# A change to a kernel

A Trainium2 kernel in raw Bass. Each change is traced through the code before it is run; then its result is given, and at the end why.

## The inputs

From the reference program:

~~~python
kernel_name = 'mk_hybrid_d2_jaxref_r8_2926e0'
~~~

The reference program's inputs, by name, type and shape:

~~~text
L0_attn_a_x: float32 [1, 2048, 128]
L0_attn_a_w_qkv: float32 [384, 128]
L0_attn_a_w_out: float32 [128, 128]
L0_attn_a_q_norm_w: float32 [8]
L0_attn_a_k_norm_w: float32 [8]
L0_attn_b_W_qk: float32 [128, 256]
L0_attn_b_b_qk: float32 [256]
L0_attn_b_W_v: float32 [128, 256]
L0_attn_b_b_v: float32 [256]
L0_attn_b_W_g: float32 [128, 256]
L0_attn_b_b_g: float32 [256]
L0_attn_b_W_o: float32 [256, 128]
L0_attn_b_b_o: float32 [128]
L0_ffn_Win: float32 [128, 64]
L0_ffn_bin_: float32 [64]
L0_ffn_W1: float32 [64, 16]
L0_ffn_b1: float32 [64, 16]
L0_ffn_W2: float32 [64, 16]
L0_ffn_b2: float32 [64]
L0_ffn_Wout: float32 [64, 128]
L0_ffn_bout: float32 [128]
L1_attn_a_W_qkv: float32 [384, 128]
L1_attn_a_W_out: float32 [128, 128]
L1_attn_b_time_decay: float32 [128]
L1_attn_b_time_first: float32 [128]
L1_attn_b_time_mix_k: float32 [1, 1, 128]
L1_attn_b_time_mix_v: float32 [1, 1, 128]
L1_attn_b_time_mix_r: float32 [1, 1, 128]
L1_attn_b_Wk: float32 [128, 128]
L1_attn_b_Wv: float32 [128, 128]
L1_attn_b_Wr: float32 [128, 128]
L1_attn_b_Wo: float32 [128, 128]
L1_ffn_ln1_w: float32 [128]
L1_ffn_ln1_b: float32 [128]
L1_ffn_ln2_w: float32 [128]
L1_ffn_ln2_b: float32 [128]
L1_ffn_conv_w: float32 [128, 1, 3]
L1_ffn_attn_w: float32 [128, 384]
L1_ffn_proj_w: float32 [128, 128]
L1_ffn_router_w: float32 [128, 4]
L1_ffn_expert_wv: float32 [4, 128, 1024]
L1_ffn_expert_proj: float32 [4, 512, 128]
~~~

## The kernel

This version passes the check below. Parts that the changes do not touch are left out, as marked.

~~~python
import numpy as np
import concourse.bass as bass
from concourse import mybir
from contextlib import ExitStack
F32 = mybir.dt.float32
BF16 = mybir.dt.bfloat16
ACT = mybir.ActivationFunctionType
ALU = mybir.AluOpType
AX = mybir.AxisListType
T, C, H = 2048, 128, 16
P = 128
NT = T // P
D = C // H
BANK = 512
QC = BANK // P
NQ = T // BANK
NEG = -1e30
PARTS = 3
KROWS = PARTS * PARTS * D
SHIFT = 2
# ... lines 21 to 25 left out
        self.sem, self.sent = sem, 0
    def at(self, n):
        return n + self.sent if self.sent else n
    def done(self, n):
        self.sent += n
class Kernel:
    def __init__(self, nc, ctx):
        self.nc, self.ctx, self.counters, self.count = nc, ctx, {}, 0
    def counter(self, name):
        if name not in self.counters:
            self.counters[name] = Counter(self.ctx.enter_context(self.nc.semaphore(name)))
        return self.counters[name]
    def sb(self, name, shape, dtype=F32, ctx=None):
        self.count += 1
        return (ctx or self.ctx).enter_context(self.nc.sbuf_tensor(f"{name}_{self.count}", shape, dtype))
    def ps(self, name, shape, ctx, dtype=F32):
        self.count += 1
        return ctx.enter_context(self.nc.psum_tensor(f"{name}_{self.count}", shape, dtype))
class Chain:
    def __init__(self, eng, counter):
        self.eng, self.counter, self.n = eng, counter, 0
    def __call__(self, ins):
        self.n += 1
        ins.then_inc(self.counter.sem, 1)
        self.eng.wait_ge(self.counter.sem, self.counter.at(self.n))
def bcast(ap, axis, n):
    a = ap.unsqueeze(axis)
    shape = list(a.shape)
    shape[axis] = n
    return a.broadcast_to(shape)
def load_stage(k, d, w):
    nc = k.nc
    with ExitStack() as ctx:
        maskf = k.sb("mask_f32", [P, P], F32, ctx)
        tp = k.ps("weight_t", [P, BANK], ctx)
        loaded, turned, kept = k.counter("loaded"), k.counter("weights_turned"), k.counter("weights_kept")
# ... lines 62 to 72 left out
        with nc.Block() as block:
            @block.sync
            def _(sp):
                with nc.allow_non_contiguous_dma(reason="per-channel vectors"):
                    for dst, src in plain:
                        sp.dma_start(dst, src).then_inc(loaded.sem, 16)
                sp.wait_ge(loaded.sem, loaded.at(16 * len(plain)))
            @block.tensor
            def _(pe):
                pe.wait_ge(loaded.sem, loaded.at(16 * len(plain)))
# ... lines 83 to 90 left out
            def _(dve):
                dve.wait_ge(loaded.sem, loaded.at(16 * len(plain)))
# ... lines 93 to 139 left out
        at = slice(half * M0, half * M0 + M0)
# ... lines 141 to 149 left out
def layer_norm(k, src, dst, ident, dst_t=None, affine=None, eps=1e-5):
    nc = k.nc
    with ExitStack() as ctx:
# ... lines 153 to 160 left out
        rows, turned, kept = ([k.counter(f"ln_{what}_{n}") for n in names] for what in ("rows", "turned", "kept"))
        half = NQ // 2
        with nc.Block() as block:
            @block.vector
            def _(dve):
# ... lines 166 to 176 left out
                for q in range(half):
# ... lines 178 to 180 left out
                    ins.then_inc(rows[0].sem, 1)
# ... lines 182 to 190 left out
            def _(act):
# ... lines 192 to 194 left out
                for q in range(half, NQ):
                    for i in range(QC * q, QC * q + QC):
                        ins = nc.scalar.activation(dst[:, i, :], src[:, i, :], ACT.Identity, bias=shift[:, i:i + 1], scale=rstd[:, i:i + 1])
                    ins.then_inc(rows[1].sem, 1)
# ... lines 199 to 207 left out
            def _(pe):
                if dst_t is not None:
                    for n in range(half):
                        for who in range(2):
                            q = n + who * half
                            pe.wait_ge(rows[who].sem, rows[who].at(n + 1))
# ... lines 214 to 297 left out
def project_stage(k, jobs, add_to=False):
    nc = k.nc
    with ExitStack() as ctx:
# ... lines 301 to 303 left out
        with nc.Block() as block:
            @block.tensor
            def _(pe):
                for n, ((chunks, dst, bias), i) in enumerate(units):
                    if n >= 8:
                        pe.wait_ge(kept.sem, kept.at(n - 7))
                    width = chunks[0][1].shape[-1]
# ... lines 311 to 315 left out
            def _(dve):
                for n, ((chunks, dst, bias), i) in enumerate(units):
                    width = chunks[0][1].shape[-1]
# ... lines 319 to 329 left out
def qkv_stage(k, w, jobs, qkv, parts_dram, mode, loads=()):
# ... lines 331 to 338 left out
    with ExitStack() as ctx:
        parts = k.sb("parts", [P, 2, 2, PARTS, QC, C], BF16, ctx)
# ... lines 341 to 345 left out
        loaded = k.counter("loaded")
# ... lines 347 to 365 left out
        def wait_raw(eng, c):
            eng.wait_ge(evacuated.sem, evacuated.at(NU * c + NU))
        def rotate(eng, chain, s, c, tmp):
            cos, sin = (t[:, tiles(c), :] for t in tables["qk"[s]])
# ... lines 370 to 375 left out
        def make_ready(eng, chain, s, c, tmp):
            if mode == "decay":
                xs = x_of(s, c).rearrange("p t (h d) -> p t h d", d=D)
                table = w["qdecay" if s == 0 else "kdecay"][:, tiles(c), :]
                last = eng.tensor_tensor(xs, xs, bcast(table, 3, D), ALU.mult)
            else:
                if c > 0:
                    eng.wait_ge(ready[s].sem, ready[s].at(c))
                last = rotate(eng, chain, s, c, tmp)
            if norm:
                chain(last)
            else:
                last.then_inc(ready[s].sem, 1)
        def normalise(eng, s, c):
            xs = x_of(s, c).rearrange("p t (h d) -> p t h d", d=D)
            eng.tensor_tensor(xs, xs, bcast(rms[:, c, :, s, :], 3, D), ALU.mult).then_inc(ready[s].sem, 1)
        with nc.Block() as block:
            @block.tensor
            def _(pe):
                def project(c):
                    for n in range(NU * c, NU * c + NU):
# ... lines 397 to 399 left out
                        width = chunks[0][1].shape[-1]
# ... lines 401 to 421 left out
            def copy_out(eng, copy, a, c):
                eng.wait_ge(turned[a].sem, turned[a].at(c + 1))
                copy(turned_sb[:, :, a, c * BANK:(c + 1) * BANK], tp[a][:]).then_inc(copied[a].sem, 1)
            @block.scalar
            def _(act):
                for n in range(NQ + 2):
                    c = n - 1
                    if 0 <= c < NQ:
                        for s in range(2):
# ... lines 431 to 433 left out
                            nc.scalar.copy(parts[:, c % 2, s, 0], x_of(s, c)).then_inc(rounded[0].sem, 1)
# ... lines 435 to 444 left out
                    if 0 <= c < NQ:
                        for s in range(2):
# ... lines 447 to 449 left out
                            nc.scalar.copy(parts[:, c % 2, s, 1], rest[:, c % 2, s]).then_inc(rounded[1].sem, 1)
# ... lines 451 to 456 left out
            def cut_rest(eng, ops, s, c):
                if 0 <= c < NQ:
                    eng.wait_ge(rounded[0].sem, rounded[0].at(2 * c + s + 1))
                    ops.tensor_tensor(rest[:, c % 2, s], x_of(s, c), parts[:, c % 2, s, 0], ALU.subtract).then_inc(left[s].sem, 1)
            def cut_last(eng, ops, s, c):
                if 0 <= c < NQ:
                    eng.wait_ge(rounded[1].sem, rounded[1].at(2 * c + s + 1))
                    if c >= 2:
                        eng.wait_ge(turned[2].sem, turned[2].at(c - 1))
                    ops.tensor_tensor(parts[:, c % 2, s, 2], rest[:, c % 2, s], parts[:, c % 2, s, 1], ALU.subtract).then_inc(left[s].sem, 1)
# ... lines 467 to 519 left out
            def _(sp):
                with nc.allow_non_contiguous_dma(reason="per-channel vectors"):
                    for dst, src in loads:
                        sp.dma_start(dst, src).then_inc(loaded.sem, 16)
                for c in range(NQ):
                    for a in range(PARTS):
                        sp.wait_ge(copied[a].sem, copied[a].at(c + 1))
                    cols = slice(c * BANK, (c + 1) * BANK)
                    for s in range(2):
                        sp.dma_start(parts_dram[s][:, :, cols], turned_sb[:, s, :, cols]).then_inc(stored.sem, 16)
                sp.wait_ge(stored.sem, stored.at(16 * 2 * NQ))
                if loads:
                    sp.wait_ge(loaded.sem, loaded.at(16 * len(loads)))
# ... lines 533 to 549 left out
HG = 4
NG = H // HG
GBUFS = 2
UNITS = [(g, j if g % 2 == 0 else NQ - 1 - j) for g in range(NG) for j in range(NQ)]
LOAD_STEPS = 10
def attention_plan():
    steps = [(u, kt) for u, (_, j) in enumerate(UNITS) for kt in range(QC * (j + 1))]
    first = [min(t for t, (v, _) in enumerate(steps) if v == u) for u in range(len(UNITS))]
    last = [max(t for t, (v, _) in enumerate(steps) if v == u) for u in range(len(UNITS))]
# ... lines 559 to 568 left out
    ends = [last[(g + 1) * NQ - 1] for g in range(NG)]
    free = [ends[g - GBUFS] + LOAD_STEPS if g >= GBUFS else -1 for g, _ in UNITS]
    ring, at = [], 0
    for t in range(-1, len(steps)):
        for half in range(2):
            for u in range(len(UNITS)):
                if t == last[u] + 3 and half == 1:
# ... lines 576 to 584 left out
    for u in range(len(UNITS)):
        if last[u] + 3 >= len(steps):
            ring.append((len(steps), 1, "out", u, None))
    assert at == len(stream)
    return steps, first, last, ring
LATE = 3
def attention_stage(k, w, v, parts_dram, scale, y):
    nc = k.nc
    STEPS, FIRST, LAST, RING = attention_plan()
    NU, NS = len(UNITS), len(STEPS)
    RBANKS, PSLOTS = 3, 6
    ROWS = KROWS + SHIFT
    counts = []
# ... lines 598 to 604 stand in the diff
        mx = k.sb("row_max", [P, HG * QC], F32, ctx)
        mxb = k.sb("row_max_parts", [P, 2, SHIFT * HG * QC], BF16, ctx)
        mxt = k.sb("row_max_turned", [SHIFT * HG * QC, 2, P], BF16, ctx)
        ot = k.sb("out_turned", [P, BANK], F32, ctx)
        masked = k.sb("masked_scores", [P, 2, BANK], F32, ctx)
        rden = k.sb("inv_denominator", [P, 2, QC, HG], F32, ctx)
        ring = [k.ps(f"stat{n}", [P, BANK], ctx) for n in range(RBANKS)]
# ... lines 612 to 619 stand in the diff
        scored, expd, pv_done = k.counter("scores_ready"), k.counter("probs_ready"), k.counter("pv_done")
        out_copied, cut = k.counter("pv_copied_out"), k.counter("probs_masked")
        v_cleared, v_ready, acc_cleared = k.counter("v_cleared"), k.counter("v_ready"), k.counter("acc_cleared")
        NL = PARTS * (HG + 1) * 16
        NPOOL = 5 * 16
        q_rows = parts_dram[0].rearrange("(h d) a t -> h a d t", d=D)
        k_rows = parts_dram[1].rearrange("(g h d) a t -> g (d a) h t", h=HG, d=D)
        OWN = [n for n, item in enumerate(RING) if item[2] == "max" and item[4][2] == UNITS[item[3]][1]]
        DIAG = [t for t, (u, kt) in enumerate(STEPS) if kt >= QC * UNITS[u][1]]
        def first_col(t):
            u, kt = STEPS[t]
# ... lines 631 to 645 stand in the diff
            def _(sp):
# ... lines 647 to 653 stand in the diff
                    g, j = UNITS[u]
                    sp.wait_ge(stat_used.sem, stat_used.at(at + 1))
# ... lines 656 to 668 stand in the diff
                todo += [(LAST[(g - GBUFS + 1) * NQ - 1] + 1, 0, g) for g in range(GBUFS, NG)]
                for _, is_shift, what in sorted(todo):
                    if is_shift:
                        load_shift(what)
                    else:
# ... lines 674 to 682 stand in the diff
                        tile = probs[:, (2 * t + hp) % PSLOTS, :, 0:P]
                        nc.gpsimd.affine_select(tile, tile, [[0, 2], [1, P]], ALU.is_ge, 0.0, base=0, channel_multiplier=-1).then_inc(cut.sem, 1)
            @block.scalar
            def _(act):
                load_q(act, 0, Q_ROWS[2:7], FIRST_COLS, begun)
                load_q(act, 0, Q_ROWS[2:7], OTHER_COLS, loaded[0])
                act.wait_ge(v_cleared.sem, v_cleared.at(1))
                nc.scalar.copy(v9[:, :, :, 0:D], v[:, :, 2 * C:3 * C].rearrange("p t (h d) -> p t h d", d=D)).then_inc(v_ready.sem, 1)
                def copy_out(u):
                    act.wait_ge(pv_done.sem, pv_done.at(LAST[u] + 1))
                    if u >= 1:
                        at = [n for n, item in enumerate(RING) if item[2] == "out" and item[3] == u - 1][0]
                        act.wait_ge(stat_full.sem, stat_full.at(at + 1))
                    nc.scalar.copy(ot[:], acc[:]).then_inc(out_copied.sem, 1)
                for t in range(NS):
                    for hp in range(2):
                        n = 2 * t + hp
# ... lines 700 to 702 left out
                        width = BANK - first_col(t)
                        nc.scalar.activation(probs[:, n % PSLOTS, :, 0:width], sc[hp][:, :, 0:width], ACT.Exp, scale=scale).then_inc(expd.sem, 1)
                        if hp == 0 and t - 2 in LAST:
# ... lines 706 to 708 left out
            def _(pe):
                def max_unit(n, u, h, s, c):
                    g, j = UNITS[u]
                    b, at = g % GBUFS, j * BANK + s * P
# ... lines 713 to 719 stand in the diff
                    rows = SHIFT * HG * QC
                    nc.tensor.transpose(ring[n % RBANKS][0:rows, 0:P // 2].bitcast(BF16), mxb[:, u % 2, :], w["ident16"][:]).then_inc(stat_full.sem, 1)
                def out_unit(n, u):
                    for i in range(QC):
                        last = nc.tensor.transpose(ring[n % RBANKS][:, i * P:(i + 1) * P], ot[:, i * P:(i + 1) * P], w["ident"][:])
                    last.then_inc(stat_full.sem, 1)
                def fill_ring(t, half):
                    for n, (at, which, kind, u, arg) in enumerate(RING):
                        if (at, which) != (t, half):
                            continue
                        if kind == "max" and arg == (0, 0, 0):
                            g = UNITS[u][0]
                            if u == 0:
                                pe.wait_ge(begun.sem, begun.at(NL - NPOOL))
                                pe.wait_ge(by_pool[0].sem, by_pool[0].at(NPOOL))
                            else:
# ... lines 736 to 741 stand in the diff
                            pe.wait_ge(out_copied.sem, out_copied.at(u + 1))
                        if n >= RBANKS:
                            pe.wait_ge(stat_used.sem, stat_used.at(n + 1 - RBANKS))
                        if kind == "max":
                            max_unit(n, u, *arg)
                        elif kind == "shift":
# ... lines 748 to 750 left out
                def scores(t, hp):
                    u, kt = STEPS[t]
                    g, j = UNITS[u]
                    b, f = g % GBUFS, first_col(t)
                    if hp == 0 and t == FIRST[u]:
# ... lines 756 to 762 stand in the diff
                    u, kt = STEPS[t]
                    g, j = UNITS[u]
                    f = first_col(t)
# ... lines 766 to 769 left out
                    for h in range(HG):
                        last = nc.tensor.matmul(acc[32 * h:32 * h + D + 1, f:BANK], v9[:, kt, g * HG + h, :], probs[:, (2 * t + h // 2) % PSLOTS, h % 2, 0:BANK - f],
                                                start=kt == 0, stop=kt == QC * j + QC - 1, tile_position=(0, 32 * h))
# ... lines 773 to 779 stand in the diff
                pe.wait_ge(acc_cleared.sem, acc_cleared.at(1))
                for t in range(NS):
                    pe.wait_ge(expd.sem, expd.at(2 * t + 1))
# ... lines 783 to 790 left out
                    fill_ring(t, 1)
                pv(NS - 1)
                fill_ring(NS, 1)
# ... lines 794 to 800 stand in the diff
                    dve.wait_ge(max_step.sem, max_step.at(chain.n))
                def max_unit(n, u, h, s, c):
                    j = UNITS[u][1]
                    col = h * QC + s
                    into = mpart[:, u % 2, col, c:c + 1]
                    if c == j:
                        width = (s + 1) * P
# ... lines 808 to 810 left out
                        nc.vector.tensor_tensor_reduce(masked[:, at % 2, 0:width], ring[n % RBANKS][:, 0:width], w["mask_row"][:, BANK - width:BANK], 1.0, NEG,
# ... lines 812 to 814 left out
                    if (h, s, c) == (HG - 1, QC - 1, j):
                        dve.wait_ge(stat_used.sem, stat_used.at(n + 1))
                        row_max(u)
                def row_max(u):
                    j = UNITS[u][1]
                    high, low = (mxb[:, u % 2, :].rearrange("p (h n i) -> p n h i", n=SHIFT, i=QC)[:, n] for n in range(SHIFT))
# ... lines 821 to 824 left out
                def shift_unit(n, u):
                    if u >= 2:
                        dve.wait_ge(shift_in[u % 2].sem, shift_in[u % 2].at(HG * 16 * (u // 2)))
                    rows = mxt.shape[0]
                    nc.vector.tensor_copy(mxt[:, u % 2, :], ring[n % RBANKS][0:rows, 0:P // 2].bitcast(BF16)).then_inc(stat_used.sem, 1)
                def out_unit(n, u):
                    g, j = UNITS[u]
                    o = ring[n % RBANKS][:].rearrange("p (t h x) -> p t h x", h=HG, x=32)
                    step(nc.vector.reciprocal(rden[:, u % 2], o[:, :, :, D]))
                    dst = y[:, j * QC:(j + 1) * QC, g * HG * D:(g + 1) * HG * D].rearrange("p t (h d) -> p t h d", d=D)
                    nc.vector.tensor_tensor(dst, o[:, :, :, 0:D], bcast(rden[:, u % 2], 3, D), ALU.mult).then_inc(stat_used.sem, 1)
                for n, (_, _, kind, u, arg) in enumerate(RING):
# ... lines 837 to 839 left out
                    elif kind == "shift":
# ... lines 841 to 843 left out
                counts.append(chain.n)
        begun.done(NL - NPOOL)
        for sig in by_pool:
# ... lines 847 to 854 stand in the diff
        stat_used.done(len(RING))
        max_step.done(counts[0])
        max_ready.done(NU)
# ... lines 858 to 862 left out
        for sig in (v_cleared, v_ready, acc_cleared):
            sig.done(1)
def spline_ffn_stage(k, w, xn_t, x):
    nc = k.nc
    HALF = T // 2
    with ExitStack() as ctx:
# ... lines 869 to 875 left out
        with nc.Block() as block:
            @block.tensor
            def _(pe):
                for c in range(2):
                    for half in range(2):
                        ins = nc.tensor.matmul(sp_in[half * M0:half * M0 + M0, c, :], w["Win"][:],
                                               xn_t[:, half * HALF + c * BANK:half * HALF + (c + 1) * BANK], start=True, stop=True,
                                               tile_position=(0, half * M0))
# ... lines 884 to 906 left out
            def _(pool):
                nc.gpsimd.tensor_tensor(x[:], x[:], bcast(w["bout"][:], 1, NT), ALU.add).then_inc(biased.sem, 1)
# ... lines 909 to 929 left out
        biased.done(1)
        out_used.done(NQ)
def chunk_stage(k, w, kk, v, q_t, k_t, width, keep, out, inner=True):
# ... lines 933 to 939 stand in the diff
        ks = k.sb("tile_k", [P, SLOTS, P], F32, ctx)
        vs = k.sb("tile_v", [P, SLOTS, H, 32 if inner else width], F32, ctx)
        state = k.sb("state", [P, SLOTS, VW], F32, ctx)
        o_ps = [k.ps(f"tile_out_ps{n}", [P, BANK], ctx) for n in range(2)]
# ... lines 944 to 950 stand in the diff
            st_ps = [k.ps(f"tile_scores_ps{n}", [P, BANK], ctx) for n in range(NB)]
        staged, masked, s_full = k.counter("tile_staged"), k.counter("tile_masked"), k.counter("tile_scored")
        o_ready, o_used, u_ready, u_kept = k.counter("tile_out"), k.counter("tile_out_used"), k.counter("state_grown"), k.counter("state_kept")
        spread_act, cleared = k.counter("tile_spread_act"), k.counter("tile_v_cleared")
# ... lines 955 to 957 left out
        with nc.Block() as block:
            @block.gpsimd
            def _(pool):
                def body(i, slot, first=False):
                    if not first:
                        pool.wait_ge(o_ready.sem, o_ready.at(i - (SLOTS - 1)))
                    nc.gpsimd.tensor_copy(qts[:, slot, :], q_t[:, bass.ds(i * P, P)]).then_inc(staged.sem, 1)
                    if inner:
                        nc.gpsimd.tensor_copy(kts[:, slot, :], k_t[:, bass.ds(i * P, P)]).then_inc(staged.sem, 1)
                        pool.wait_ge(staged.sem, staged.at(i * NS + 1))
                        nc.gpsimd.tensor_tensor(qx[:, slot, 0:HP, :], bcast(qts[:, slot, :], 1, HP), bcast(w["headmask"][:, 0:HP], 2, P), ALU.mult).then_inc(staged.sem, 1)
                    if inner:
                        nc.gpsimd.tensor_copy(ks[:, slot, :], kk[:, bass.ds(i, 1), :]).then_inc(staged.sem, 1)
                        nc.gpsimd.tensor_copy(vs[:, slot, :, 0:width], v[:, bass.ds(i, 1), :].rearrange("p o (h e) -> p (o h) e", e=width)).then_inc(staged.sem, 1)
                if inner:
                    nc.gpsimd.memset(vs[:], 0.0).then_inc(cleared.sem, 1)
                    pool.wait_ge(cleared.sem, cleared.at(1))
                for slot in range(SLOTS):
                    body(slot, slot, first=True)
                with pool.Fori(1, NT // SLOTS) as n:
                    for slot in range(SLOTS):
                        body(SLOTS * n + slot, slot)
            @block.tensor
            def _(pe):
                def scores(i, slot, first=False):
# ... lines 983 to 985 left out
                        pe.wait_ge(staged_v.sem, staged_v.at(i + 1))
                    if inner:
                        if not first:
# ... lines 989 to 996 stand in the diff
                    pe.wait_ge(masked.sem, masked.at(i * NB + NB))
                    if not first:
                        pe.wait_ge(pv_copied.sem, pv_copied.at(i))
                    for h in range(H):
                        g, j = h % QC, h // QC
                        ins = nc.tensor.matmul(pv_ps[32 * g:32 * g + 32, j * P:(j + 1) * P], vs[:, slot, h, :], sm[:, slot % 2, j, g * P:(g + 1) * P],
                                               start=True, stop=True, tile_position=(0, 32 * g))
                    ins.then_inc(pv_ready.sem, 1)
                def finish(i, slot, first_two=False):
# ... lines 1006 to 1009 left out
                    if inner:
                        pe.wait_ge(pv_copied.sem, pv_copied.at(i + 1))
                        rows = w["ident"][:].rearrange("p (g e) -> p g e", e=32)[:, :, 0:width]
                        for j in range(H // QC):
                            ins = nc.tensor.matmul(o[:, j * QC * width:(j + 1) * QC * width].rearrange("p (g e) -> p g e", e=width),
                                                   ot[:, j * P:(j + 1) * P], rows, start=False, stop=j == H // QC - 1)
                    ins.then_inc(o_ready.sem, 1)
                def body(i, slot, step=None):
                    scores(i, slot, first=step == 0)
                    if step is None or step >= 2:
                        finish(i - 2, (slot - 2) % SLOTS, first_two=step in (2, 3))
                    if inner and step != 0:
                        within(i - 1, (slot - 1) % SLOTS, first=step == 1)
                for i in range(SLOTS):
                    body(i, i, step=i)
                with pe.Fori(1, NT // SLOTS) as n:
                    for slot in range(SLOTS):
# ... lines 1027 to 1032 left out
            def _(dve):
                nc.vector.memset(state[:, 0, :], 0.0).then_inc(u_kept.sem, 1)
                def stage_k(i, slot, first=False):
                    if not first:
                        dve.wait_ge(o_ready.sem, o_ready.at(i - (SLOTS - 1)))
# ... lines 1038 to 1041 left out
                def body(i, slot, first_two=False, early=False, last=False, ahead=True):
                    par = slot % 2
                    if inner:
                        for b in range(NB):
                            dve.wait_ge(s_full.sem, s_full.at(i * NB + (b + 1)))
                            if b == 0 and not first_two:
                                dve.wait_ge(pv_ready.sem, pv_ready.at(i - 1))
                            nc.vector.tensor_tensor(sm[:, par, b, :].rearrange("p (j t) -> p j t", t=P), st_ps[b][:].rearrange("p (j t) -> p j t", t=P),
                                                    bcast(w["keep_kq"][:], 1, QC), ALU.mult).then_inc(masked.sem, 1)
                    if not last:
# ... lines 1052 to 1054 left out
                        nc.vector.tensor_tensor(state[:, (slot + 1) % SLOTS, :], u_ps[:, 0:VW], keep, ALU.mult).then_inc(u_kept.sem, 1)
                    if not inner and ahead:
                        stage_k(i + 2, (slot + 2) % SLOTS, first=first_two)
                for i in range(SLOTS):
                    body(i, i, first_two=i < 2, early=i < 3)
                with dve.Fori(1, NT // SLOTS - 1) as n:
                    for slot in range(SLOTS):
                        body(SLOTS * n + slot, slot)
                for slot in range(SLOTS):
                    body(NT - SLOTS + slot, slot, last=slot == SLOTS - 1, ahead=slot < 2)
            @block.scalar
# ... lines 1066 to 1072 stand in the diff
                    act.wait_ge(pv_ready.sem, pv_ready.at(i + 1))
                    if not first:
                        act.wait_ge(o_ready.sem, o_ready.at(i))
                    nc.scalar.copy(ot[:], pv_ps[:]).then_inc(pv_copied.sem, 1)
# ... lines 1077 to 1079 left out
                if inner:
                    for slot in range(SLOTS):
                        spread_heads(slot, slot)
                def stage_v(i, slot):
                    nc.scalar.copy(vs[:, slot, :, 0:width], v[:, bass.ds(i, 1), :].rearrange("p o (h e) -> p (o h) e", e=width)).then_inc(staged_v.sem, 1)
                if not inner:
                    for slot in range(SLOTS):
                        stage_v(slot, slot)
                def body(i, slot, first=False, more=True):
                    if inner:
                        copy_pv(i, first=first)
                        if more:
                            spread_heads(i + SLOTS, slot)
                    take_out(i, slot % 2)
                    if not inner and more:
                        stage_v(i + SLOTS, slot)
                body(0, 0, first=True)
                for slot in range(1, SLOTS):
                    body(slot, slot)
                with act.Fori(1, NT // SLOTS - 1) as n:
                    for slot in range(SLOTS):
                        body(SLOTS * n + slot, slot)
# ... lines 1102 to 1178 left out
def retention_heads_stage(k, w, v, parts_dram, part, diag, ret):
    nc = k.nc
    LONG = 2 * BANK
    ACTU = [(i, 0, min(i * P, LONG)) for i in range(5, NT)]
    DVEU = []
    for i in range(1, NT):
        at = 0 if i < 5 else LONG
# ... lines 1186 to 1188 left out
    ND = NT // QC
# ... lines 1190 to 1193 left out
    with ExitStack() as ctx:
# ... lines 1195 to 1203 left out
        loaded = [k.counter(f"ret_rows_loaded{n}") for n in range(2)]
        a_full, a_used, d_full, d_used = (k.counter("abs_" + n) for n in ("act_full", "act_used", "dve_full", "dve_used"))
        v_ready, abs_ready = k.counter("ret_v_ready"), k.counter("own_abs_ready")
        o_ready, o_used, cleared = k.counter("own_out_ready"), k.counter("own_out_used"), k.counter("abs_cleared")
# ... lines 1208 to 1216 left out
        with nc.Block() as block:
            @block.sync
            def _(sp):
                def body(h, par, first=False):
                    if not first:
                        sp.wait_ge(a_full.sem, a_full.at(h * NA - NA))
                        sp.wait_ge(d_full.sem, d_full.at(h * NV - NV))
                    for a in range(PARTS):
                        at = slice(a * PARTS * D, (a + 1) * PARTS * D)
                        sp.dma_start(qm[at, par, :], bcast(q_rows[h, a], 0, PARTS)).then_inc(loaded[par].sem, 16)
                        sp.dma_start(km[at, par, :], k_rows[h]).then_inc(loaded[par].sem, 16)
# ... lines 1228 to 1233 left out
            def _(pool):
                nc.gpsimd.memset(part[:], 0.0).then_inc(cleared.sem, 1)
                pool.wait_ge(cleared.sem, cleared.at(1))
                nc.gpsimd.memset(twice[:], 0.0).then_inc(cleared.sem, 1)
                pool.wait_ge(cleared.sem, cleared.at(2))
                nc.gpsimd.memset(twice[:, VD:VD + 1], 2.0).then_inc(cleared.sem, 1)
                pool.wait_ge(cleared.sem, cleared.at(3))
                nc.gpsimd.memset(vh[:], 0.0).then_inc(cleared.sem, 1)
                pool.wait_ge(cleared.sem, cleared.at(4))
                nc.gpsimd.memset(vh[:, :, :, VD:VD + 1], -1.0).then_inc(cleared.sem, 1)
                pool.wait_ge(cleared.sem, cleared.at(5))
# ... lines 1245 to 1257 left out
            def _(pe):
# ... lines 1259 to 1276 left out
                def body(h, turn, par, first=False, second=False):
                    pe.wait_ge(loaded[par].sem, loaded[par].at(turn * NL + NL))
                    for kind, n in order:
                        if kind == "a":
# ... lines 1281 to 1283 left out
                            i, at, width = ACTU[n]
# ... lines 1285 to 1297 left out
                        else:
                            i, at, width = DVEU[n - ND]
# ... lines 1300 to 1314 left out
            def _(act):
                act.wait_ge(cleared.sem, cleared.at(1))
# ... lines 1317 to 1335 left out
            def _(dve):
                dve.wait_ge(cleared.sem, cleared.at(1))
# ... lines 1338 to 1343 left out
                def body(h, par, first=False, first_two=False):
                    for n in range(NV):
# ... lines 1346 to 1352 left out
                        else:
                            i, at, width = DVEU[n - ND]
# ... lines 1355 to 1378 left out
def retention_norm_stage(k, w, part, diag, ret, gate, x):
    nc = k.nc
    eps = float(np.finfo(np.float32).eps)
    with ExitStack() as ctx:
# ... lines 1383 to 1387 left out
        with nc.Block() as block:
# ... lines 1389 to 1394 left out
            def _(pool):
                nc.gpsimd.tensor_tensor(gate[:], gate[:], ret[:], ALU.mult).then_inc(gated.sem, 1)
                nc.gpsimd.tensor_tensor(x[:], x[:], bcast(w["b_o"][:], 1, NT), ALU.add).then_inc(biased.sem, 1)
# ... lines 1398 to 1528 left out
        for sig in (max_ready, den_ready, num_ready, add_ready):
# ... lines 1530 to 1652 left out
def store_stage(k, x, out):
    nc = k.nc
    stored = k.counter("stored")
    with nc.Block() as block:
        @block.sync
        def _(sp):
            sp.dma_start(out.rearrange("o (t p) c -> p (o t) c", p=P), x[:]).then_inc(stored.sem, 16)
            sp.wait_ge(stored.sem, stored.at(16))
# ... lines 1661 to 1738 left out
def build(nc, d, out):
    ctx = ExitStack()
    with ctx:
        k = Kernel(nc, ctx)
# ... lines 1743 to 1749 stand in the diff
            ("w_o_r", [P, 2, C], F32), ("b_o", [P, C], F32),
            ("Win", [P, M0], F32), ("bin", [P, 1], F32), ("W1", [P, INNER], F32), ("b1", [P, INNER], F32),
            ("W2", [P, INNER], F32), ("b2", [P, 1], F32), ("Wout", [P, C], F32), ("bout", [P, C], F32),
            ("mix", [P, 3], F32), ("decay", [P, 1], F32), ("first", [P, 1], F32),
# ... lines 1754 to 1756 left out
        parts_dram = [nc.dram_tensor(f"{n}_parts", (C, PARTS, T), BF16, kind="Internal").ap() for n in "qk"]
# ... lines 1758 to 1777 left out
def shape_constants():
    t = np.arange(T, dtype=np.float32)
    freq = (1.0 / np.float32(10000.0) ** (np.arange(0, D // 2, dtype=np.float32) * np.float32(2.0) / np.float32(D))).astype(np.float32)
    ang = (t[:, None] * freq[None, :]).astype(np.float32)
    cos, sin = np.cos(ang), np.sin(ang)
    def tiles(a):
        return np.ascontiguousarray(a.reshape(NT, P, -1).transpose(1, 0, 2)).astype(np.float32)
    n = np.arange(P)
    head = np.arange(H, dtype=np.float64)
    gamma = np.log1p(-2.0 ** (-5.0 - head))
    pos = np.arange(T, dtype=np.float64)[:, None]
    decay_sum = -np.expm1(gamma * (pos + 1)) / -np.expm1(gamma)
    row = n // D
    return {
        "c_mask_qk": np.where(n[None, :] > n[:, None], NEG, 0.0).astype(np.float32),
        "c_keep_kq": (n[:, None] <= n[None, :]).astype(np.float32),
# ... lines 1794 to 1800 stand in the diff
        "c_kdecay": tiles(np.exp(gamma * (T // 2 - pos))),
    }
def kernel(**inputs):
# ... lines 1804 to 1818 left out
~~~

## The check

Each version is built for the chip and then run in the instruction-level simulator with its race detector on. The run must end, and the outputs must be finite and agree with the reference within bounds. A version can fail by a data race, a semaphore race, a deadlock, NaN or inf, wrong values, a read of memory that it has not written, or a refusal by the build. The simulator fills memory that was never written with NaN and refuses most reads of bytes that still belong to an earlier tile.

## Change 1, to the kernel above

~~~diff
--- before.py
+++ after.py
@@ -598,7 +598,6 @@
     with ExitStack() as ctx:
         uq = k.sb("group_q", [P, GBUFS, HG, T], BF16, ctx)
         uk = k.sb("group_k", [P, GBUFS, HG, T], BF16, ctx)
-        minus = k.sb("minus_one", [SHIFT, BANK], BF16, ctx)
         probs = k.sb("probs", [P, PSLOTS, 2, BANK], F32, ctx)
         v9 = k.sb("v_ones", [P, NT, H, D + 1], F32, ctx)
         mpart = k.sb("max_part", [P, 2, HG * QC, NQ], F32, ctx)
@@ -612,8 +611,9 @@
         sc = [k.ps(f"score{n}", [P, 2, BANK], ctx) for n in range(2)]
         acc = k.ps("pv", [P, BANK], ctx)
         loaded, begun = [k.counter(f"group_loaded{b}") for b in range(GBUFS)], k.counter("first_block_loaded")
+        cleared = [k.counter(f"shift_rows_cleared{b}") for b in range(GBUFS)]
         by_pool = [k.counter(f"rows_loaded_by_pool{n}") for n in range(2)]
-        minus_ready, minus_loaded = k.counter("minus_ready"), k.counter("minus_loaded")
+        q_padded, k_padded = k.counter("q_rows_padded"), k.counter("k_rows_padded")
         shift_in = [k.counter(f"shift_rows_loaded{n}") for n in range(2)]
         stat_full, stat_used = k.counter("stat_bank_full"), k.counter("stat_bank_used")
         max_step, max_ready = k.counter("max_step"), k.counter("row_max_ready")
@@ -631,15 +631,20 @@
             return max(0, kt - QC * UNITS[u][1]) * P
         def loads_of(g):
             return NL * (g // GBUFS + 1) - (0 if g % GBUFS else NPOOL)
-        def load_k(eng, g, cols, sig):
-            for a in range(PARTS):
+        def load_k(eng, g, parts, cols, sig):
+            for a in parts:
                 at = slice(a * PARTS * D, (a + 1) * PARTS * D)
                 eng.dma_start(uk[at, g % GBUFS, :, cols], k_rows[g][:, :, cols]).then_inc(sig.sem, 16)
         def load_q(eng, g, rows, cols, sig):
             for h, a in rows:
                 at = slice(a * PARTS * D, (a + 1) * PARTS * D)
                 eng.dma_start(uq[at, g % GBUFS, h, cols], bcast(q_rows[g * HG + h, a][:, cols], 1, PARTS)).then_inc(sig.sem, 16)
-        Q_ROWS = [(h, a) for h in range(HG) for a in range(PARTS)]
+        def wait_padded(eng, piece):
+            eng.wait_ge(q_padded.sem, q_padded.at(piece + 1))
+            eng.wait_ge(k_padded.sem, k_padded.at(piece + 1))
+        PADDED = slice(64, P)
+        PIECES = [(0, slice(0, BANK)), (0, slice(BANK, T)), (1, slice(0, T))]
+        Q_ROWS = [(h, a) for a in range(PARTS) for h in range(HG)]
         FIRST_COLS, OTHER_COLS, ALL_COLS = slice(0, BANK), slice(BANK, T), slice(0, T)
         with nc.Block() as block:
             @block.sync
@@ -647,7 +652,10 @@
                 def load_group(g):
                     if g >= GBUFS:
                         sp.wait_ge(scored.sem, scored.at(2 * LAST[(g - GBUFS + 1) * NQ - 1] + 2))
-                    load_k(sp, g, ALL_COLS, loaded[g % GBUFS])
+                        sp.dma_start(uq[KROWS:ROWS, g % GBUFS, :, :], uq[P - SHIFT:P, g % GBUFS, :, :]).then_inc(cleared[g % GBUFS].sem, 16)
+                    else:
+                        wait_padded(sp, 2)
+                    load_k(sp, g, range(PARTS), ALL_COLS, loaded[g % GBUFS])
                     load_q(sp, g, Q_ROWS, ALL_COLS, loaded[g % GBUFS])
                 def load_shift(u):
                     at = [n for n, item in enumerate(RING) if item[2] == "shift" and item[3] == u][0]
@@ -656,13 +664,11 @@
                     for h in range(HG):
                         rows = uq[KROWS:ROWS, g % GBUFS, h, j * BANK:(j + 1) * BANK].rearrange("n (i q) -> n i q", q=P)
                         sp.dma_start(rows, mxt[h * SHIFT * QC:(h + 1) * SHIFT * QC, u % 2, :]).then_inc(shift_in[u % 2].sem, 16)
-                load_k(sp, 0, FIRST_COLS, begun)
-                load_q(sp, 0, Q_ROWS[0:2], FIRST_COLS, begun)
-                sp.wait_ge(minus_ready.sem, minus_ready.at(1))
-                ones = uk[KROWS:ROWS].rearrange("r b h t -> r (b h t)").rearrange("r (c t) -> r c t", t=BANK)
-                sp.dma_start(ones, bcast(minus[:], 1, GBUFS * HG * NQ)).then_inc(minus_loaded.sem, 16)
-                load_k(sp, 0, OTHER_COLS, loaded[0])
-                load_q(sp, 0, Q_ROWS[0:2], OTHER_COLS, loaded[0])
+                for piece, (cols, sig) in enumerate(((FIRST_COLS, begun), (OTHER_COLS, loaded[0]))):
+                    load_k(sp, 0, (0, 1), cols, sig)
+                    load_q(sp, 0, Q_ROWS[0:2], cols, sig)
+                    wait_padded(sp, piece)
+                    load_k(sp, 0, (2,), cols, sig)
                 load_shift(0)
                 load_group(1)
                 todo = [(item[0], 1, item[3]) for item in RING if item[2] == "shift" and item[3] > 0]
@@ -674,9 +680,21 @@
                         load_group(what)
             @block.gpsimd
             def _(pool):
-                load_q(pool, 0, Q_ROWS[7:], FIRST_COLS, by_pool[0])
+                def pad_k(piece):
+                    b, cols = PIECES[piece]
+                    nc.gpsimd.memset(uk[PADDED, b, :, cols], -1.0).then_inc(k_padded.sem, 1)
+                pad_k(0)
+                load_q(pool, 0, Q_ROWS[7:8], FIRST_COLS, by_pool[0])
+                wait_padded(pool, 0)
+                load_q(pool, 0, Q_ROWS[8:], FIRST_COLS, by_pool[0])
+                pad_k(1)
+                load_q(pool, 0, Q_ROWS[7:8], OTHER_COLS, by_pool[1])
+                wait_padded(pool, 1)
+                load_q(pool, 0, Q_ROWS[8:], OTHER_COLS, by_pool[1])
                 nc.gpsimd.memset(v9[:], 1.0).then_inc(v_cleared.sem, 1)
-                load_q(pool, 0, Q_ROWS[7:], OTHER_COLS, by_pool[1])
+                pool.wait_ge(v_cleared.sem, v_cleared.at(1))
+                pad_k(2)
+                pool.wait_ge(k_padded.sem, k_padded.at(len(PIECES)))
                 for n, t in enumerate(DIAG):
                     for hp in range(2):
                         pool.wait_ge(expd.sem, expd.at(2 * t + hp + 1))
@@ -713,7 +731,7 @@
                     own = c == j
                     width = (s + 1) * P if own else BANK
                     out = ring[n % RBANKS]
-                    last = nc.tensor.matmul(out[:, 0:width], uq[0:KROWS, b, h, at:at + P], uk[0:KROWS, b, h, c * BANK:c * BANK + width],
+                    last = nc.tensor.matmul(out[:, 0:width], uq[:, b, h, at:at + P], uk[:, b, h, c * BANK:c * BANK + width],
                                             start=True, stop=True)
                     last.then_inc(stat_full.sem, 1)
                 def shift_unit(n, u):
@@ -736,6 +754,10 @@
                                 pe.wait_ge(loaded[g % GBUFS].sem, loaded[g % GBUFS].at(loads_of(g)))
                             if u == 1:
                                 pe.wait_ge(by_pool[1].sem, by_pool[1].at(NPOOL))
+                            if g >= GBUFS:
+                                pe.wait_ge(cleared[g % GBUFS].sem, cleared[g % GBUFS].at(16 * (g // GBUFS)))
+                            elif u < 2 or g == 1:
+                                wait_padded(pe, 2 if g else u)
                         elif kind == "shift":
                             pe.wait_ge(max_ready.sem, max_ready.at(u + 1))
                         elif kind == "out":
@@ -756,7 +778,7 @@
                         pe.wait_ge(shift_in[u % 2].sem, shift_in[u % 2].at(HG * 16 * (u // 2 + 1)))
                     for i in range(2):
                         h = 2 * hp + i
-                        last = nc.tensor.matmul(sc[hp][:, i, 0:BANK - f], uk[0:ROWS, b, h, kt * P:(kt + 1) * P], uq[0:ROWS, b, h, j * BANK + f:(j + 1) * BANK],
+                        last = nc.tensor.matmul(sc[hp][:, i, 0:BANK - f], uk[:, b, h, kt * P:(kt + 1) * P], uq[:, b, h, j * BANK + f:(j + 1) * BANK],
                                                 start=True, stop=True)
                     last.then_inc(scored.sem, 1)
                 def pv(t):
@@ -773,7 +795,6 @@
                     last.then_inc(pv_done.sem, 1)
                 fill_ring(-1, 0)
                 fill_ring(-1, 1)
-                pe.wait_ge(minus_loaded.sem, minus_loaded.at(16))
                 for hp in range(2):
                     scores(0, hp)
                 pe.wait_ge(v_ready.sem, v_ready.at(1))
@@ -794,7 +815,8 @@
             @block.vector
             def _(dve):
                 chain = Chain(dve, max_step)
-                nc.vector.memset(minus[:], -1.0).then_inc(minus_ready.sem, 1)
+                for b, cols in PIECES:
+                    nc.vector.memset(uq[PADDED, b, :, cols], 0.0).then_inc(q_padded.sem, 1)
                 nc.vector.memset(acc[:], 0.0).then_inc(acc_cleared.sem, 1)
                 def step(ins):
                     chain(ins)
@@ -847,8 +869,10 @@
             sig.done(NPOOL)
         for b in range(GBUFS):
             loaded[b].done(loads_of(NG - GBUFS + b))
-        minus_ready.done(1)
-        minus_loaded.done(16)
+        for sig in (q_padded, k_padded):
+            sig.done(len(PIECES))
+        for b in range(GBUFS):
+            cleared[b].done(16 * (NG // GBUFS - 1))
         for sig in shift_in:
             sig.done(HG * 16 * NU // 2)
         stat_full.done(len(RING))
@@ -933,7 +957,7 @@
     nc = k.nc
     VW = H * width
     NB = H * P // BANK
-    HP = H // 2
+    HP = QC // 2
     SLOTS = 4
     with ExitStack() as ctx:
         qts = k.sb("tile_q_t", [P, SLOTS, P], F32, ctx)
@@ -944,7 +968,7 @@
         u_ps = k.ps("state_ps", [P, BANK], ctx)
         if inner:
             kts = k.sb("tile_k_t", [P, SLOTS, P], F32, ctx)
-            qx = k.sb("tile_q_heads", [P, SLOTS, H, P], F32, ctx)
+            qx = k.sb("tile_q_heads", [P, SLOTS, QC, P], F32, ctx)
             sm = k.sb("tile_scores", [P, 2, NB, BANK], F32, ctx)
             ot = k.sb("tile_out_turned", [P, BANK], F32, ctx)
             pv_ps = k.ps("tile_pv_ps", [P, BANK], ctx)
@@ -989,8 +1013,9 @@
                             pe.wait_ge(masked.sem, masked.at(i * NB))
                         pe.wait_ge(spread_act.sem, spread_act.at(i + 1))
                         for b in range(NB):
-                            nc.tensor.matmul(st_ps[b][:], kts[:, slot, :], qx[:, slot, b * QC:(b + 1) * QC, :].rearrange("p j t -> p (j t)"),
-                                             start=True, stop=True).then_inc(s_full.sem, 1)
+                            rows = slice(b * QC * D, (b + 1) * QC * D)
+                            nc.tensor.matmul(st_ps[b][:], kts[rows, slot, :], qx[rows, slot, :, :].rearrange("p j t -> p (j t)"),
+                                             start=True, stop=True, tile_position=(b * QC * D, 0)).then_inc(s_full.sem, 1)
                     pe.wait_ge(u_kept.sem, u_kept.at(i + 1))
                     nc.tensor.matmul(u_ps[:, 0:VW].rearrange("p (h e) -> p h e", e=width), ks[:, slot, :], vs[:, slot, :, 0:width], start=first, stop=True, skip_group_check=True).then_inc(u_ready.sem, 1)
                 def within(i, slot, first=False):
@@ -1066,7 +1091,7 @@
             def _(act):
                 def spread_heads(i, slot):
                     act.wait_ge(staged.sem, staged.at(i * NS + 1))
-                    for h in range(HP, H):
+                    for h in range(HP, QC):
                         ins = nc.scalar.activation(qx[:, slot, h, :], qts[:, slot, :], ACT.Copy, scale=w["headmask"][:, h:h + 1])
                     ins.then_inc(spread_act.sem, 1)
                 def copy_pv(i, first=False):
@@ -1743,7 +1768,7 @@
         w = {name: k.sb(name, shape, dtype) for name, shape, dtype in [
             ("X", [P, NT, C], F32), ("wT", [P, 12, C], F32), ("ident", [P, P], F32), ("ident16", [P, P], BF16),
             ("mask_row", [P, BANK], F32), ("keep_kq", [P, P], F32),
-            ("cos", [P, NT, D], F32), ("sin", [P, NT, D], F32), ("headmask", [P, H], F32),
+            ("cos", [P, NT, D], F32), ("sin", [P, NT, D], F32), ("headmask", [P, QC], F32),
             ("bd16", [P, H * VD], F32), ("bd9", [P, H * (D + 1)], F32),
             ("qdecay", [P, NT, H], F32), ("kdecay", [P, NT, H], F32), ("qn", [P, D], F32), ("kn", [P, D], F32),
             ("w_qkv_r", [P, BANK], F32), ("b_qkv_r", [P, BANK], F32), ("w_g", [P, H * VD], F32), ("b_g", [P, H * VD], F32),
@@ -1794,7 +1819,7 @@
         "c_ident": np.eye(P, dtype=np.float32),
         "c_cos": tiles(np.concatenate([cos, cos], 1)),
         "c_sin": tiles(np.concatenate([-sin, sin], 1)),
-        "c_headmask": (row[:, None] == np.arange(H)[None, :]).astype(np.float32),
+        "c_headmask": (row[:, None] % QC == np.arange(QC)[None, :]).astype(np.float32),
         "c_bd16": (row[:, None] == np.arange(H * VD)[None, :] // VD).astype(np.float32),
         "c_bd9": (row[:, None] == np.arange(H * (D + 1))[None, :] // (D + 1)).astype(np.float32),
         "c_qdecay": tiles(np.exp(gamma * (pos - T // 2)) / np.sqrt(decay_sum)),
~~~

### Trace

1. The diff, hunk by hunk.
- Attention buffers: `minus` goes. Semaphores `minus_ready` and `minus_loaded` go; `cleared[0..1]`, `q_padded` and `k_padded` arrive.
- Helpers: `load_k` takes `parts`; `wait_padded`, `PADDED`, `PIECES` are new; `Q_ROWS` becomes a-major.
- SP: clears shift rows by DMA, new load order. Pool: `pad_k` memsets of `uk`, moved `v9` memset. PE: full 128-row operands in both score products, new waits. DVE: memsets of `uq`.
- Totals: `done` calls for the new counters.
- Chunk stage: `HP` 8 to 2, `qx` heads 16 to 4, scores by 32-row tiles, ACT head loop.
- `headmask` becomes [P, 4], its constant `row % QC`.

2. Row numbers. D = 128/16 = 8, KROWS = 72, ROWS = 74. Part a occupies rows 24a..24a+23: 0..23, 24..47, 48..71. `PADDED` is 64..127, so its memsets overlap only part 2, on rows 64..71. Could a pad land after a load it should precede? `Q_ROWS` indices 0..3 are a=0, 4..7 a=1, 8..11 a=2. SP's `Q_ROWS[0:2]` and ACT's `Q_ROWS[2:7]` hold only a=0 and a=1, rows below 48. Pool's `Q_ROWS[7:8]` is (3,1), rows 24..47. Pool's `Q_ROWS[8:]` comes after `wait_padded(pool, 0)`, or 1 for the other columns. SP's `load_k(sp, 0, (2,), cols, sig)` comes after `wait_padded(sp, piece)`. Each part-2 load is therefore behind its pad.

3. Pieces: buffer 0 columns 0..511, buffer 0 columns 512..2047, buffer 1 whole. DVE raises `q_padded` to 1, 2, 3 in that order; Pool raises `k_padded` likewise. `wait_padded(piece)` asks for piece+1 of each. Each counter has a single incrementing engine, and the Trainium skill's TensorE page gives VectorE and GpSimd FIFO queues, GpSimd's being per core. An instruction increments only when all eight cores finish, so value p+1 covers piece p. `load_group(1)` waits for 3 on both, ahead of all buffer 1 loads.

4. Load counts. NL = 3·5·16 = 240, NPOOL = 80. `begun`: SP 2+2+1 and ACT 5, ten DMAs, 160 = NL−NPOOL. `loaded[0]` for the other columns is again 160 = `loads_of(0)`. `by_pool` gets 1+4 = 5 DMAs, 80 each. `load_group` gives 3+12 = 15 DMAs, 240. Then `loads_of(1)` = 240, `loads_of(2)` = 400, `loads_of(3)` = 480. Every count agrees.

5. Does PE read padding before it is written? The new wait sits at the level of `if u == 1`, so it runs for the first max item of each unit. u=0 is (g=0, j=0): queries and keys 0..511 only, and PE waits piece 0. u=1 waits piece 1, and u=2, 3 follow it on PE. Group 1 waits piece 2. Groups 2 and 3 reuse buffers already waited for. No row from 72 up reaches the array unwritten.

6. Values in the max product. Rows 72..127 of `uk` are -1 and of `uq` must be 0. For unit u the query block is j's own columns, whose shift rows are written only after that unit's shift transpose, which follows its maxima. The shift DMAs of the other units of the same group touch other columns. In the score product rows 72 and 73 give minus the shift as before and rows 74..127 add -0. The sums match the old formula.

7. Reuse by group 2. Buffer 0 still holds group 0's shifts in rows 72..73. SP waits `scored` for the last score of group 0, then issues the copy from rows 126..127, which were zeroed in piece 0/1 and are never written later. SP passed `wait_padded(sp, 2)` earlier, so the source is ordered. Old shift DMAs finished before the scores that SP waited for, as PE waits `shift_in` first. The copy and the part loads write different rows. Could the copy overtake the new shift DMA? The DMA page says that two DMAs on one queue are unordered. However `load_shift` waits `stat_used` for the shift item, which follows maxima that PE began only after `cleared` ≥ 16·(g//2) = 16. Groups 2 and 3 give one increment of 16 per buffer, matching `16 * (NG // GBUFS - 1)`. This reuse closes.

8. Deadlock search. DVE's memsets have no wait before them. Pool's first wait needs DVE piece 0 and its own pad; its second likewise. Then `v9`, then `pad_k(2)`; none needs SP, ACT or PE. ACT's `v_cleared` wait and PE's `v_ready` are fed. SP's `load_shift(0)` needs maxima of u=0, fed by first-column loads issued earlier on SP, ACT and Pool. `load_group(1)` comes after, and PE asks for group 1 only later. No cycle is visible.

9. Removed waits. `minus_loaded` protected rows 72..73 of `uk`; now `k_padded` does. Removing Pool's old order around `v9` loses nothing: ACT still waits `v_cleared`. Pool's `affine_select` touches `probs`, unaffected.

10. Operand legality. The memsets start at partition 64 on 64 rows, bf16 SBUF, legal for VectorE and GpSimd. The clearing DMA moves [2, 4, 2048] bf16 within SBUF, dim 0 being partitions on both sides.

11. Chunk heads. Channel row n has head n//8. The new mask is 1 where head % 4 == j. Score bank b contracts rows 32b..32b+31, heads 4b..4b+3; with column block j only head 4b+j survives. The old bank b took `qx[:, 4b+j]`, the same head. `within` reads head h at bank h//4, block h%4: consistent. Pool writes heads 0..1, ACT `range(2, 4)`; all four are covered. Waits `staged` and `spread_act` keep one increment per instruction group, so `NS` stays.

12. Row tiles: K = 32, output 128 partitions, positions (0,0), (32,0), (64,0), (96,0), matching the operands' start partitions, both operands on the same rows. The TensorE page permits 0/32/64/96. Could concurrent row tiles collide in PSUM? The skill forbids different row tiles in one bank; here the outputs are `st_ps[0..3]`, each [P, 512] F32, one full bank apiece. Each has `start=True`, so no bit state is inherited. DVE waits `s_full` per bank, and matmuls complete in order. The next write of the banks waits `masked` at i·4. Closed.

13. `headmask` uses in unprinted lines cannot be checked; the printed uses take columns 0..3 only. Space shrinks: `qx` loses 24 KiB per partition, `minus` goes.

14. Weighing: no fault was found. The riskiest new access is the clearing of rows 72..73 for groups 2 and 3, closed by `pe.wait_ge(cleared[g % GBUFS].sem, ...)`; next is the row tile at 96, closed by matching starts and separate banks. The forecast is a pass, with some doubt left for the builder's view of row tiles.

Verdict before the run: it passes the check (chance of passing: 85 in 100).

### Result

The version passed the check. It also gave the right result on a Trainium2 chip.

## Why change 1 passed

A near version failed with a data race:

~~~text
RaceCondition: Serialization hazard (Pool instruction with Q7 core 0 writing SBUF partitions 64-79 then Pool instruction with Q7 core 4 writing SBUF partitions 64-79): the earlier instruction is Pool instruction #47 and engine Pool is only synchronized with Pool instructions through #46 when the current instruction issues; two Q7 cores both reading, or both writing, the same 16 SBUF partitions at the same time can corrupt data and hang the Pool engine (seen on trn2 hardware). Make the Pool engine wait for the earlier instruction's completion before it issues the current one.
Earlier instruction:
[cut]
~~~

From that version to this one:

~~~diff
--- before.py
+++ after.py
@@ -695,4 +695,5 @@
                 pool.wait_ge(v_cleared.sem, v_cleared.at(1))
                 pad_k(2)
+                pool.wait_ge(k_padded.sem, k_padded.at(len(PIECES)))
                 for n, t in enumerate(DIAG):
                     for hp in range(2):
~~~

The likeliest place to break was the Pool queue, where memsets on partitions 64..127 now sit beside instructions that likely start at partition 0. `PADDED = slice(64, P)` starts at partition 64. Q7 cores are counted from the operand's start partition, so in `pad_k` core 0 writes partitions 64-79. In the whole-height `affine_select` on `probs`, core 4 writes those partitions. The rule comes from the message: two cores both writing the same 16 partitions can corrupt data and hang Pool, even in different tensors, so Pool must wait for completion first.

The near version lacked only `pool.wait_ge(k_padded.sem, k_padded.at(len(PIECES)))` after `pad_k(2)`. Its message names core 0, then core 4, on partitions 64-79; the pair is likely the last memset and the first `affine_select`. The `expd` wait gives no cover: the first exponentials need buffer 0 and `load_shift(0)`, which SP issues before `wait_padded(sp, 2)`, and the `v9` memset, which Pool issues before `pad_k(2)`. The added line waits for 3, all three pads.

The other switches are covered too. `wait_padded(pool, 1)` stands between `pad_k(1)` and the `v9` memset, and `pool.wait_ge(v_cleared.sem, v_cleared.at(1))` between `v9` and `pad_k(2)`.

The trace in hindsight. The pass was forecast without closing the risk that decides the near pair: the Q7 core overlap appears in no step. Steps 2 to 7 soundly close the loads, counts, padding and reuse, and step 12 the row tiles.

Step 9 is false: "Pool's `affine_select` touches `probs`, unaffected." A different tensor does not help, since both instructions write partitions 64-79 through different cores; the `k_padded` wait for 3 protects it.

Step 14 is false in naming the clearing of rows 72..73 as the riskiest access; the near run failed at the Pool handover.

Steps 11 (`NS`) and 13 (`headmask` uses) rested on left-out lines. The pass settles both doubts, and the builder's view of the row tile at 96; the chip run gave the right result as well.

To carry over. When a change adds a Pool instruction whose operand starts at a partition other than 0, map its cores from that start and check for a completion wait or a drain between it and each other Pool instruction in which a different core also reads, or also writes, the same 16 partitions, even when the tensors differ.
